# A change to a kernel

A Trainium2 kernel in raw Bass. Each change is traced through the code before it is run; then its result is given, and at the end why.

## The inputs

From the reference program:

~~~python
kernel_name = 'mk_cond_resid_d1_seqx_r2_c37050'
_drawn_inputs = setup_inputs
def setup_inputs(seed: int=0):
    np.random.seed(seed)
    _w = jnp.asarray
    def _rec_inputs():
        import jax
        import jax.numpy as jnp
        _rk = jax.random.key(seed)
        x = 7.22e-05 + 1 * jax.random.normal(jax.random.fold_in(_rk, 1), (8, 512, 1024), jnp.float32)
        _lenS = 512 - jax.random.randint(jax.random.fold_in(_rk, 7), (8,), 0, max(1, 512 // 4) + 1, jnp.int32)
        _lenS2 = 512 - jax.random.randint(jax.random.fold_in(_rk, 8), (8,), 0, max(1, 512 // 4) + 1, jnp.int32)
        cond_2048 = jax.random.bernoulli(jax.random.fold_in(_rk, 11), 0.5063, (8, 1024)).astype(jnp.float32)
        return (x, cond_2048)
    x, cond_2048 = _rec_inputs()
    def _L0_cond_setup():
        import jax, jax.numpy as jnp
        import numpy as np
        NH = 8
        NEG = -1e+30
        key = jax.random.key(seed)
        k1, k2, k3, k4 = jax.random.split(key, 4)
        B, D, T = (4, 512, 1024)
        x = jax.random.normal(k1, (B, D, T), dtype=jnp.float32)
        mask = jax.random.randint(k2, (B, T), 0, 2).astype(jnp.float32)
        lim = float(np.sqrt(6.0 / (D + D)))
        Wq = jax.random.uniform(k3, (D, D), dtype=jnp.float32, minval=-lim, maxval=lim)
        Wo = jax.random.uniform(k4, (D, D), dtype=jnp.float32, minval=-lim, maxval=lim)
        return {'x': x, 'mask': mask, 'Wq': Wq, 'Wo': Wo}
    _L0_cond_all = _L0_cond_setup()
    _L0_cond_in = {k: v for k, v in _L0_cond_all.items() if k in ('Wq', 'Wo')}
    del _L0_cond_all
    return {'x': x, 'cond_2048': cond_2048, 'L0_cond_Wq': _L0_cond_in['Wq'], 'L0_cond_Wo': _L0_cond_in['Wo']}
def setup_inputs(seed=0):
    import zlib
    import numpy as np
    out = dict(_drawn_inputs(seed))
    spreads = {}
    factors = {}
    for name, (base, spread) in spreads.items():
        noise = np.random.default_rng([zlib.crc32(name.encode()), seed]).standard_normal(out[name].shape)
        drawn = base * np.exp(spread * noise) if base else spread * noise
        out[name] = jnp.asarray(drawn.astype(out[name].dtype))
    for name, factor in factors.items():
        out[name] = (out[name] * factor).astype(out[name].dtype)
    return out
~~~

## The kernel

This version passes the check below. Parts that the changes do not touch are left out, as marked.

~~~python
from contextlib import ExitStack
import concourse.bass as bass
from concourse import mybir
F32 = mybir.dt.float32
F32R = mybir.dt.float32r
F16 = mybir.dt.float16
I32 = mybir.dt.int32
U32 = mybir.dt.uint32
ALU = mybir.AluOpType
ACT = mybir.ActivationFunctionType
AX = mybir.AxisListType
P = 128
NB, D, T, NH, DK = 8, 512, 1024, 8, 64
NT = T // P
NC = D // P
NP = NH // 2
SCALE = 1.0 / 8.0
NEG = -1e30
NARROW = 576
QS = 130
class Queues:
    def __init__(self, sems, counts=None):
        self.sems = sems
        self.counts = dict(counts or {})
        self.items = {e: [] for e in ("pe", "act", "dve", "pool", "sp")}
    def put(self, eng, waits, fn, sem=None, inc=1):
        mark = None
        if sem is not None:
            self.counts[sem] = self.counts.get(sem, 0) + inc
            mark = (sem, self.counts[sem])
        self.items[eng].append(([w for w in waits if w is not None], fn, sem, inc))
        return mark
    def run(self, eng, engine, met):
        for waits, fn, sem, inc in self.items[eng]:
            for name, value in waits:
                if met.get(name, 0) < value:
                    engine.wait_ge(self.sems[name], value)
                    met[name] = value
            ins = fn(engine)
# ... lines 40 to 50 stand in the diff
    with ExitStack() as ctx:
        def sb(name, shape, dt, stack=ctx):
            return stack.enter_context(nc.sbuf_tensor(name, shape, dt))
        sems = {n: ctx.enter_context(nc.semaphore("s_" + n)) for n in SEMS}
        G = [ctx.enter_context(nc.psum_tensor(f"G{i}", [P, 1024], F32)) for i in range(2)]
        E = [ctx.enter_context(nc.psum_tensor(f"E{i}", [P, 512], F32)) for i in range(2)]
# ... lines 57 to 82 stand in the diff
        wo_l = sb("wo_l", [P, NC, D], F32R)
        cm = sb("cm", [P, NC, D], F32)
        with ExitStack() as stage:
            wq_f = sb("wq_f", [P, NC, D], F32, stage)
# ... lines 87 to 92 stand in the diff
        k_wq = put("sp", [], lambda e: e.dma_start(wq_f[:, :, :], wqt.rearrange("(c p) o -> p c o", p=P)), "wq", 16)
        k_wo = put("sp", [], lambda e: e.dma_start(wo_f[:, :, :], wot.rearrange("(c p) o -> p c o", p=P)), "wo", 16)
        k_wn = put("sp", [], lambda e: e.dma_start(wn_f[:, :, :], wqn.rearrange("(c p) o -> p c o", p=P)), "wn", 16)
# ... lines 96 to 101 stand in the diff
        k = put("pool", [], lambda e: e.memset(ones16[:, :], 1.0), "c_pool")
        put("pool", [k], lambda e: e.affine_select(out=ident[:, :], in_=ident[:, :], compare_op=ALU.not_equal,
                                                   fill=1.0, base=0, pattern=[[-1, P]], channel_multiplier=1))
        k_const = put("pool", [], lambda e: e.affine_select(
            out=below[:, :], in_=below[:, :], compare_op=ALU.is_ge, fill=1.0, base=0, pattern=[[-1, P]],
            channel_multiplier=1), "c_pool")
        def dve(waits, fn):
# ... lines 109 to 116 stand in the diff
        put("pe", [k_m, k_const], lambda e: e.matmul(G[0][:, 0:64], below[:, :], m16[:, :], start=True, stop=True))
        k_pre = put("pe", [], lambda e: e.matmul(G[1][:, 0:64], ones16[:, :], m16[:, :], start=True, stop=True),
                    "c_pe")
        tot = G[1][:, 0:64].rearrange("p (b t) -> p b t", b=NB)
        k = dve([], lambda e: e.memset(base[:, :, 0:1], 0.0))
        for t in range(NT):
            k = dve([k, k_pre], lambda e, t=t: e.tensor_tensor(base[:, :, t + 1:t + 2], base[:, :, t:t + 1],
                                                               tot[:, :, t:t + 1], ALU.add))
        count = base[:, :, NT:NT + 1].to_broadcast([P, NB, NT])
        k_rank = dve([k], lambda e: e.tensor_tensor(rank[:, :, :], base[:, :, 0:NT],
                                                    G[0][:, 0:64].rearrange("p (b t) -> p b t", b=NB), ALU.add))
        k_keep = dve([], lambda e: e.tensor_tensor(keep[:, :, :], tval[:, :, :], count, ALU.is_lt))
        k_top = dve([], lambda e: e.reduce_max(top[:, :], base[:, :, NT:NT + 1], AX.XY))
        dve([], lambda e: e.tensor_scalar(live[:, :], base[0:1, :, NT], 1.0, None, ALU.max))
        dve([k_keep], lambda e: e.tensor_scalar(drop[:, :, :], keep[:, :, :], -1.0, 1.0, ALU.mult, ALU.add))
        k_flag = dve([k_top], lambda e: e.tensor_copy(flag[:, :], top[:, :]))
        k = dve([k_rank], lambda e: e.tensor_tensor(zpos[:, :, :], tval[:, :, :], rank[:, :, :], ALU.subtract))
# ... lines 134 to 154 stand in the diff
                plans.append(plan(nc, sb, st, Queues(sems, q.counts), "n", narrow, True, locals()))
        with ExitStack() as st:
            plans.append(plan(nc, sb, st, Queues(sems, q.counts), "w", T, False, locals()))
        block = ctx.enter_context(nc.Block())
        def body(name):
            def run(e):
                met = {}
                q.run(name, e, met)
                for sem, value in ready:
                    if met.get(sem, 0) < value:
                        e.wait_ge(sems[sem], value)
                        met[sem] = value
                if len(plans) == 2:
                    n = e.value_load(flag[0:1, 0:1])
                    with e.If(n < narrow + 1):
                        plans[0].run(name, e, dict(met))
                    with e.Else():
                        plans[1].run(name, e, dict(met))
                else:
                    plans[0].run(name, e, dict(met))
            return run
# ... lines 176 to 179 left out
        block.sync(body("sp"))
def interleave(main, side):
    out, s = [], 0
    for i, a in enumerate(main):
        out.append(a)
        upto = (i + 1) * len(side) // len(main)
        out += side[s:upto]
        s = upto
    return out + side[s:]
# ... lines 189 to 198 stand in the diff
    nA = 3 if overlap else 1
    nB2 = 2 if overlap else 1
    nV = 2 if overlap else 1
    nX = 13 if overlap else 8
# ... lines 203 to 222 stand in the diff
    mx = t("mx", [P, 2, NT], F32)
    off = t("off", [1, KW], F32)
    def halves(ps):
        return ps[:, :].rearrange("p (a n) -> p a n", a=2)[:, :, 0:HW]
    def halves_sb(t_):
        return t_[:, :].rearrange("p (a n) -> p a n", a=2)
    g_free = [None, None]
    g_next = [0]
    def g_take():
        i = g_next[0] % 2
        g_next[0] += 1
        return i
    e_free = [None, None]
    e_next = [0]
    p_free = [[None, None] for _ in range(nP)]
    p_next = [0]
    x_out = {}
    x_slot = {}
    k = {}
# ... lines 242 to 266 stand in the diff
        return (b % 2) * 5 + kt if kt < KT else 10 + kt - KT
    def gather(b):
        for kt in range(NT):
            s = slot_of(b, kt)
            k["x", b, kt] = put("pool", [k["idx", b], x_out.get(s)], lambda e, s=s, kt=kt: e.indirect_dma_start(
                out=xs[s][:, :], out_offset=None, in_=xt,
                in_offset=bass.IndirectOffsetOnAxis(ap=idx[:, b, kt:kt + 1], axis=0)), f"x{s}", 16)
# ... lines 274 to 315 stand in the diff
            out=out, out_offset=bass.IndirectOffsetOnAxis(ap=idx[:, b, kt:kt + 1], axis=0),
            in_=xs[s][:, :], in_offset=None), f"o{s}", 16)
    def x_tile(b, kt):
        g = g_take()
        x = xs[slot_of(b, kt)]
        for c in range(NC):
            kk = put("pe", [k["x", b, kt], g_free[g]] if c == 0 else [], lambda e, c=c: e.transpose(
# ... lines 323 to 344 stand in the diff
        g_free[g] = k_v
        hi = QT[:, kt, :, DK:2 * DK]
        k_h = put("act", [k_v, k.get(("tb", b - 1, NH - 1))], lambda e: e.activation(
            hi, v[:, kt, :].rearrange("p (h n) -> p h n", h=NH), ACT.Copy), "q_hi")
        k["q", b] = put("dve", [k_h], lambda e: e.tensor_tensor(
            QT[:, kt, :, 0:DK], v[:, kt, :].rearrange("p (h n) -> p h n", h=NH), hi.bitcast(F32), ALU.subtract),
            "q_lo")
    def ta(b, h):
        n = b * NH + h
        i = n % nA
        g = g_take()
        for kt in range(KT):
            kk = put("pe", [k["q", b], g_free[g]] if kt == 0 else [], lambda e, kt=kt: e.transpose(
                G[g][:, kt * P:(kt + 1) * P], QT[:, kt, h, 0:P].bitcast(F32), ident[:, :]),
                "ta_mm" if kt == KT - 1 else None)
        k_a = put("act", [kk, k.get(("ex", n - nA))], lambda e: e.activation(A[i][:, :], G[g][:, 0:KW], ACT.Copy), "a")
        g_free[g] = k_a
        k["a", n] = k_a
        old = k.get(("ex", n - nA))
        put("sp", [k_a, old], lambda e: e.dma_start(Ap[i][0:DK, :].bitcast(F32), A[i][DK:P, 0:W].bitcast(F32)), f"ap{i}", 16)
        k["ap", n] = put("sp", [], lambda e: e.dma_start(Ap[i][DK:P, :].bitcast(F32), A[i][0:DK, 0:W].bitcast(F32)), f"ap{i}", 16)
        put("sp", [], lambda e: e.dma_start(B1[i][0:DK, :].bitcast(F32), A[i][DK:P, :].bitcast(F32)), f"b1{i}", 16)
        k["b1", n] = put("sp", [k["off"]], lambda e: e.dma_start(B1[i][DK + 1:DK + 2, :].bitcast(F32), off[:, :]),
                         f"b1{i}", 16)
    def mxu(b, h, kt):
        n = b * NH + h
        a = A[n % nA]
        g = g_take()
        for f in range(2):
            kk = put("pe", [k["a", n], g_free[g]] if f == 0 else [], lambda e, f=f: e.matmul(
                G[g][:, 512 * f:512 * f + HW], a[DK:P, kt * P:(kt + 1) * P], a[DK:P, f * HW:(f + 1) * HW],
                start=True, stop=True), "s_mm" if f == 1 else None)
        km = put("dve", [kk], lambda e: e.reduce_max(mx[:, n % 2, kt:kt + 1], halves(G[g]), AX.XY), "mx")
        g_free[g] = km
        if kt == KT - 1:
            k["negm", n] = put("dve", [km], lambda e: e.tensor_scalar(
                QT[:, :, h, 2 * DK:2 * DK + 1], mx[:, n % 2, 0:KT].rearrange("p (t o) -> p t o", o=1), -1.0, None,
                ALU.mult), "negm")
    def tb(b, h):
        n = b * NH + h
        g = g_take()
        for kt in range(KT):
            kk = put("pe", [k["negm", n], k["e1"], g_free[g]] if kt == 0 else [], lambda e, kt=kt: e.transpose(
                G[g][0:DK + 2, kt * P:(kt + 1) * P], QT[:, kt, h, DK:2 * DK + 2].bitcast(F32), ident[:, :]),
                "tb_mm" if kt == KT - 1 else None)
        k["tb", b, h] = kk
        k["b2", n] = put("act", [kk, k.get(("ex", n - nB2))], lambda e: e.activation(
            B2[n % nB2][:, :], G[g][0:DK + 2, 0:W], ACT.Copy), "b2")
        g_free[g] = k["b2", n]
    def exu(b, h, kt):
        n = b * NH + h
        i = n % nA
        s = p_next[0] % nP
        p_next[0] += 1
        for f in range(2):
            w = e_next[0] % 2
            e_next[0] += 1
            put("pe", [k["b2", n], k["b1", n], k["b1row"], e_free[w]], lambda e, f=f, w=w: e.matmul(
                E[w][:, 0:HW], B1[i][:, kt * P:(kt + 1) * P], B2[n % nB2][:, f * HW:(f + 1) * HW],
                start=True, stop=False))
            kk = put("pe", [k["ap", n]], lambda e, f=f, w=w: e.matmul(
# ... lines 406 to 412 stand in the diff
        a = acc[h % 2]
        if kt == 0:
            p_free[s][0] = None
            return
        s0 = k["p", n, 0][0]
        before = k.get(("den_mm", n // 2 - 1)) if kt == 1 else k["acc", n]
        k["acc", n] = put("pool", [ke, before], lambda e: e.tensor_tensor(
            a[:, :], Pb[s][:, :], Pb[s0][:, :] if kt == 1 else a[:, :], ALU.add), "acc")
        if kt == 1:
            p_free[s0][0] = k["acc", n]
        p_free[s][0] = k["acc", n]
    def pvu(b, p, kt, heads):
        for f in range(2):
            for e_ in heads:
# ... lines 427 to 433 stand in the diff
                if last:
                    p_free[s][1] = kk
        k["pv", b] = kk
    def divide(b, p):
        n = b * NP + p
        g = g_take()
        for f in range(2):
            for e_ in range(2):
                kk = put("pe", [k["acc", 2 * n], k["acc", 2 * n + 1], g_free[g]], lambda e, f=f, e_=e_: e.matmul(
# ... lines 443 to 462 stand in the diff
                n += 1
        k["y_mm"] = kk
        x = xs[slot_of(b, kt)]
        k["y", b, kt] = put("dve", [kk, k["xadj", b, kt]], lambda e: e.scalar_tensor_tensor(
# ... lines 467 to 499 stand in the diff
                for kt in range(KT):
                    mxu(b, h, kt)
                tb(b, h)
                for kt in range(KT):
                    exu(b, h, kt)
# ... lines 505 to 565 stand in the diff
    for s in range(nX):
        put("pool", [x_out[s]], lambda e: e.nop())
    return q
def kernel(**inputs):
    import numpy as _np
    import concourse.bacc as _bacc
    from concourse import mybir as _mybir
# ... lines 573 to 575 left out
    wq = _np.asarray(inputs["L0_cond_Wq"])
    wo = _np.asarray(inputs["L0_cond_Wo"])
    arrays = {
        "xt": _np.ascontiguousarray(x.transpose(0, 2, 1)).reshape(NB * T, D),
        "maskp": _np.ascontiguousarray(mask.reshape(NB, NT, P).transpose(2, 0, 1)).reshape(P, NB * NT),
        "wqt": _np.ascontiguousarray(wq.T),
        "wot": _np.ascontiguousarray(wo.T),
        "wqn": _np.ascontiguousarray(wq),
    }
    nc = _bacc.Bacc("TRN2", target_bir_lowering=False, num_devices=1)
    args = [nc.dram_tensor(n, a.shape, _mybir.dt.from_np(a.dtype), kind="ExternalInput").ap()
            for n, a in arrays.items()]
    args.append(nc.dram_tensor("out", (NB * T, D), _mybir.dt.float32, kind="ExternalOutput").ap())
# ... lines 589 to 592 left out
~~~

## The check

Each version is built for the chip and then run in the instruction-level simulator with its race detector on. The run must end, and the outputs must be finite and agree with the reference within bounds. A version can fail by a data race, a semaphore race, a deadlock, NaN or inf, wrong values, a read of memory that it has not written, or a refusal by the build. The simulator fills memory that was never written with NaN and refuses most reads of bytes that still belong to an earlier tile. The race detector takes semaphore waits and drains, with what follows from them, as order. Queue order serves between TensorE's matmuls and transposes, except in the row-tile case below; on another engine it does not order a compute instruction's write after an earlier compute instruction's read, whatever the distance. It also counts as data races, when nothing orders them, two engines on one PSUM bank and 32-partition quadrant, reads included; two matmuls from different row tiles of one tiling mode into one bank and quadrant; and two Pool instructions in which different Q7 cores both read or both write the same 16 partitions, the cores being counted from each operand's start partition. A wait on an engine's compute instruction covers its earlier compute instructions. Most reads of SBUF or PSUM bytes last written under another tensor's name are refused, padding included.

## Change 1, to the kernel above

~~~diff
--- before.py
+++ after.py
@@ -40,11 +40,12 @@
             if sem is not None:
                 ins.then_inc(self.sems[sem], inc)
 SEMS = ["wq", "wo", "wn", "mk", "c_pool", "c_dve", "c_pe", "c_act",
-        "oh", "oh_mm", "idx_mm", "idx", "xsum", "xbar_mm", "xbar", "const_mm", "const", "xadj",
+        "place", "idx", "xsum", "xbar_mm", "xbar", "const_mm", "const", "xadj",
         "xt_mm", "xt_hi", "xt_lo", "q_mm", "v", "q_hi", "q_lo",
         "ta_mm", "a", "s_mm", "mx", "negm", "tb_mm", "b2", "e_mm", "exp", "acc", "pv", "den_mm",
-        "off", "rd", "ctx", "ctx_hi", "ctx_lo", "y_mm", "y"]
+        "off", "den", "num", "rd", "ctx", "ctx_hi", "ctx_lo", "y_mm", "y"]
 SEMS += [f"ap{i}" for i in range(3)] + [f"b1{i}" for i in range(3)]
+SEMS += [f"pl{i}" for i in range(NB)]
 SEMS += [f"x{i}" for i in range(13)] + [f"o{i}" for i in range(13)]
 def attention_kernel(nc: bass.Bass, xt: bass.AP, maskp: bass.AP, wqt: bass.AP, wot: bass.AP,
                      wqn: bass.AP, out: bass.AP, narrow: int = NARROW):
@@ -57,26 +58,15 @@
         O = ctx.enter_context(nc.psum_tensor("O", [P, 1024], F32))
         ident = sb("ident", [P, P], F32)
         ones = sb("ones", [P, P], F32)
-        below = sb("below", [P, P], F16)
-        ones16 = sb("ones16", [P, P], F16)
-        iota_i = sb("iota_i", [P, 64], I32)
-        tval = sb("tval", [P, NB, NT], F32)
-        tval16 = sb("tval16", [P, NB, NT], F16)
+        place = sb("place", [P, NB, NT], I32)
+        token = sb("token", [P, NB, NT], I32)
+        order_d = nc.dram_tensor("order", (NB * T, 1), I32, kind="Internal").ap()
         row16 = sb("row16", [P, T], F16)
-        m0 = sb("m0", [P, NB * NT], F32)
-        m = sb("m", [P, NB, NT], F32)
-        m16 = sb("m16", [P, NB * NT], F16)
-        base = sb("base", [P, NB, NT + 1], F32)
-        rank = sb("rank", [P, NB, NT], F32)
-        zpos = sb("zpos", [P, NB, NT], F32)
-        pos = sb("pos", [P, NB, NT], F32)
         keep = sb("keep", [P, NB, NT], F32)
         drop = sb("drop", [P, NB, NT], F32)
-        top = sb("top", [P, 1], F32)
         flag = sb("flag", [P, 1], I32)
         live = sb("live", [1, NB], F32)
-        oh = sb("oh", [P, T], F16)
-        idx = sb("idx", [P, NB, NT], U32)
+        idx = sb("idx", [P, NB, NT], I32)
         wq_h = sb("wq_h", [P, NC, D], F32R)
         wq_l = sb("wq_l", [P, NC, D], F32R)
         wo_h = sb("wo_h", [P, NC, D], F32R)
@@ -87,6 +77,20 @@
             wo_f = sb("wo_f", [P, NC, D], F32, stage)
             wn_f = sb("wn_f", [P, NC, D], F32, stage)
             rowi = sb("rowi", [P, T], I32, stage)
+            below = sb("below", [P, P], F16, stage)
+            ones16 = sb("ones16", [P, P], F16, stage)
+            iota_i = sb("iota_i", [P, 64], I32, stage)
+            tval = sb("tval", [P, NB, NT], F32, stage)
+            first = sb("first", [P, NB, NT], I32, stage)
+            place2 = sb("place2", [P, NB, NT], I32, stage)
+            m0 = sb("m0", [P, NB * NT], F32, stage)
+            m = sb("m", [P, NB, NT], F32, stage)
+            m16 = sb("m16", [P, NB * NT], F16, stage)
+            base = sb("base", [P, NB, NT + 1], F32, stage)
+            rank = sb("rank", [P, NB, NT], F32, stage)
+            zpos = sb("zpos", [P, NB, NT], F32, stage)
+            pos = sb("pos", [P, NB, NT], F32, stage)
+            top = sb("top", [P, 1], F32, stage)
         q = Queues(sems)
         put = q.put
         k_mk = put("sp", [], lambda e: e.dma_start(m0[:, :], maskp), "mk", 16)
@@ -96,6 +100,8 @@
         put("pool", [], lambda e: e.iota(iota_i[:, :], pattern=[[0, NB], [P, NT]], base=0, channel_multiplier=1))
         k_iota = put("pool", [], lambda e: e.iota(rowi[:, :], pattern=[[1, T]], base=0, channel_multiplier=0),
                      "c_pool")
+        put("pool", [], lambda e: e.iota(first[:, :, :], pattern=[[T, NB], [0, NT]], base=0, channel_multiplier=0))
+        put("pool", [], lambda e: e.iota(token[:, :, :], pattern=[[T, NB], [P, NT]], base=0, channel_multiplier=1))
         put("pool", [], lambda e: e.memset(ident[:, :], 0.0))
         put("pool", [], lambda e: e.memset(below[:, :], 0.0))
         put("pool", [], lambda e: e.memset(ones[:, :], 1.0))
@@ -109,8 +115,6 @@
             return put("dve", waits, fn, "c_dve")
         k_row = dve([k_iota], lambda e: e.tensor_copy(row16[:, :], rowi[:, :]))
         dve([k_iota], lambda e: e.tensor_copy(tval[:, :, :], iota_i[:, :].rearrange("p (b t) -> p b t", b=NB)))
-        k_tval = dve([k_iota], lambda e: e.tensor_copy(tval16[:, :, :],
-                                                       iota_i[:, :].rearrange("p (b t) -> p b t", b=NB)))
         dve([k_mk], lambda e: e.tensor_scalar(m[:, :, :].rearrange("p b t -> p (b t)"), m0[:, :], 0.0, None,
                                               ALU.not_equal))
         k_m = dve([k_mk], lambda e: e.tensor_scalar(m16[:, :], m0[:, :], 0.0, None, ALU.not_equal))
@@ -134,21 +138,13 @@
         k = dve([k], lambda e: e.tensor_tensor(zpos[:, :, :], zpos[:, :, :], count, ALU.add))
         k = dve([k], lambda e: e.tensor_tensor(pos[:, :, :], rank[:, :, :], zpos[:, :, :], ALU.subtract))
         k = dve([k], lambda e: e.tensor_tensor(pos[:, :, :], pos[:, :, :], m[:, :, :], ALU.mult))
-        k_pos = dve([k], lambda e: e.tensor_tensor(pos[:, :, :], pos[:, :, :], zpos[:, :, :], ALU.add))
-        for name, src, hi, lo, key in (("q", wq_f, wq_h, wq_l, k_wq), ("o", wo_f, wo_h, wo_l, k_wo)):
-            k = put("act", [key], lambda e, src=src, hi=hi: e.activation(hi[:, :, :], src[:, :, :], ACT.Copy), "c_act")
-            k_w = dve([k, key], lambda e, src=src, hi=hi, lo=lo: e.tensor_tensor(
-                lo[:, :, :], src[:, :, :], hi[:, :, :].bitcast(F32), ALU.subtract))
-        k_cms = [k_pre, k_pre]
-        for d in range(NC):
-            for c in range(NC):
-                k_cmm = put("pe", [k_wn, k_wo, k_cms[d % 2]], lambda e, d=d, c=c: e.matmul(
-                    O[:, 512 * (d % 2):512 * (d % 2) + 512], wn_f[:, c, d * P:(d + 1) * P], wo_f[:, c, :],
-                    start=c == 0, stop=c == NC - 1), "c_pe")
-            k_cm = put("act", [k_cmm], lambda e, d=d: e.activation(cm[:, d, :], O[:, 512 * (d % 2):512 * (d % 2) + 512],
-                                                                  ACT.Copy), "c_act")
-            k_cms[d % 2] = k_cm
-        ready = [k_w, k_cm, k_pos, k_tval, k_row, k_keep, k_flag, k_const, k_rank]
+        k = dve([k], lambda e: e.tensor_tensor(place[:, :, :], pos[:, :, :], zpos[:, :, :], ALU.add))
+        dve([k], lambda e: e.tensor_scalar(place2[:, :, :], place[:, :, :], 7, None, ALU.logical_shift_right))
+        k = dve([k], lambda e: e.tensor_scalar(place[:, :, :], place[:, :, :], P - 1, 3, ALU.bitwise_and,
+                                               ALU.logical_shift_left))
+        k = dve([k], lambda e: e.tensor_tensor(place[:, :, :], place[:, :, :], place2[:, :, :], ALU.add))
+        k_pos = dve([k, k_const], lambda e: e.tensor_tensor(place[:, :, :], place[:, :, :], first[:, :, :], ALU.add))
+        ready = [k_pos, k_row, k_keep, k_flag, k_const, k_rank]
         plans = []
         if narrow:
             with ExitStack() as st:
@@ -189,10 +185,10 @@
 def plan(nc, sb, stack, q, tag, W, overlap, env):
     put = q.put
     G, E, O = env["G"], env["E"], env["O"]
-    ident, ones, live, idx, oh = env["ident"], env["ones"], env["live"], env["idx"], env["oh"]
-    pos, row16, tval16, keep, drop = env["pos"], env["row16"], env["tval16"], env["keep"], env["drop"]
+    ident, ones, live, idx = env["ident"], env["ones"], env["live"], env["idx"]
+    row16, keep, drop, place, token, order_d = (env[n] for n in ("row16", "keep", "drop", "place", "token", "order_d"))
     wq_h, wq_l, wo_h, wo_l, cm = env["wq_h"], env["wq_l"], env["wo_h"], env["wo_l"], env["cm"]
-    xt, out = env["xt"], env["out"]
+    xt, out, wq_f, wo_f, wn_f = (env[n] for n in ("xt", "out", "wq_f", "wo_f", "wn_f"))
     KT = -(-W // P)
     KW = KT * P
     HW = W // 2
@@ -203,20 +199,22 @@
     nP = 10 if overlap else 3
     def t(name, shape, dt):
         return sb(f"{tag}_{name}", shape, dt, stack)
-    V = [t(f"V{i}", [P, KT, D], F32) for i in range(nV)]
+    Pb = [t(f"P{i}", [P, W], F32) for i in range(nP)]
     ctx_h = t("ctx_h", [P, NP, KW], F32R)
     ctx_l = t("ctx_l", [P, NP, KW], F32R)
+    V = [t(f"V{i}", [P, KT, D], F32) for i in range(nV)]
     xs = [t(f"xs{i}", [P, D], F32) for i in range(nX)]
-    xh = t("xh", [P, NC, P], F32R)
-    xl = t("xl", [P, NC, P], F32R)
+    nT = 2 if overlap else 1
+    xhs = [t(f"xh{i}", [P, NC, P], F32R) for i in range(nT)]
+    xls = [t(f"xl{i}", [P, NC, P], F32R) for i in range(nT)]
     QT = t("QT", [P, KT, NH, QS], F32R)
     A = [t(f"A{i}", [P, KW], F32R) for i in range(nA)]
     Ap = [t(f"Ap{i}", [P, W], F32R) for i in range(nA)]
     B1 = [t(f"B1{i}", [DK + 2, KW], F32R) for i in range(nA)]
     B2 = [t(f"B2{i}", [DK + 2, W], F32R) for i in range(nB2)]
-    Pb = [t(f"P{i}", [P, W], F32) for i in range(nP)]
     acc = [t(f"acc{i}", [P, W], F32) for i in range(2)]
     rd = t("rd", [P, W], F32)
+    cf = t("cf", [P, W], F32)
     const = t("const", [P, D], F32)
     xsum = t("xsum", [P, D], F32)
     xbar = t("xbar", [P, D], F32)
@@ -242,25 +240,33 @@
     for i in range(nA):
         k["b1row"] = put("dve", [], lambda e, i=i: e.memset(B1[i][DK:DK + 1, :].bitcast(F32), 1.0), "c_dve")
     k["e1"] = put("dve", [], lambda e: e.memset(QT[:, :, :, 2 * DK + 1].bitcast(F32), 1.0), "c_dve")
-    if KW > W:
-        k["pad"] = put("dve", [], lambda e: e.memset(ctx_h[:, :, W:KW].bitcast(F32), 0.0), "c_dve")
-        k["pad"] = put("dve", [], lambda e: e.memset(ctx_l[:, :, W:KW].bitcast(F32), 0.0), "c_dve")
+    def split_weights(src, hi, lo, key):
+        kh = put("act", [key], lambda e: e.activation(hi[:, :, :], src[:, :, :], ACT.Copy), "c_act")
+        return put("dve", [kh], lambda e: e.tensor_tensor(lo[:, :, :], src[:, :, :], hi[:, :, :].bitcast(F32),
+                                                         ALU.subtract), "c_dve")
+    def both_weights():
+        ke = [None, None]
+        for d in range(NC):
+            for c in range(NC):
+                kk = put("pe", [env["k_wn"], env["k_wo"], ke[d % 2]], lambda e, d=d, c=c: e.matmul(
+                    O[:, 512 * (d % 2):512 * (d % 2) + 512], wn_f[:, c, d * P:(d + 1) * P], wo_f[:, c, :],
+                    start=c == 0, stop=c == NC - 1), "c_pe" if c == NC - 1 else None)
+            ke[d % 2] = k["cm"] = put("act", [kk], lambda e, d=d: e.activation(
+                cm[:, d, :], O[:, 512 * (d % 2):512 * (d % 2) + 512], ACT.Copy), "c_act")
+    def weights():
+        k["wq"] = split_weights(wq_f, wq_h, wq_l, env["k_wq"])
+        k["wo"] = split_weights(wo_f, wo_h, wo_l, env["k_wo"])
+        both_weights()
+        if KW > W:
+            put("dve", [k["cm"]], lambda e: e.memset(ctx_h[:, :, W:KW].bitcast(F32), 0.0))
+            k["pad"] = put("dve", [], lambda e: e.memset(ctx_l[:, :, W:KW].bitcast(F32), 0.0), "c_dve")
     def order(b):
-        g = g_take()
         for tt in range(NT):
-            k_oh = put("dve", [k.get("oh_mm")], lambda e, tt=tt: e.tensor_scalar(
-                oh[:, :], row16[:, :], pos[:, b, tt:tt + 1], None, ALU.is_equal), "oh")
-            for j in range(NT):
-                ws = [k_oh, g_free[g]] if j == 0 else []
-                last = j == NT - 1
-                def mm(e, tt=tt, j=j):
-                    return e.matmul(G[g][:, j:j + 1], oh[:, j * P:(j + 1) * P], tval16[:, b, tt:tt + 1],
-                                    start=tt == 0 and j == 0, stop=tt == NT - 1, skip_group_check=True)
-                kk = put("pe", ws, mm, "oh_mm" if last else None)
-            k["oh_mm"] = kk
-        k["idx", b] = put("dve", [k["oh_mm"]], lambda e: e.tensor_scalar(
-            idx[:, b, :], G[g][:, 0:NT], float(b * T), None, ALU.add), "idx")
-        g_free[g] = k["idx", b]
+            kk = put("pool", [], lambda e, tt=tt: e.indirect_dma_start(
+                out=order_d, out_offset=bass.IndirectOffsetOnAxis(ap=place[:, b, tt:tt + 1], axis=0),
+                in_=token[:, b, tt:tt + 1], in_offset=None), f"pl{b}", 16)
+        k["idx", b] = put("sp", [kk], lambda e: e.dma_start(
+            idx[:, b, :], order_d[b * T:(b + 1) * T, 0:1].rearrange("(p t) o -> p (t o)", p=P)), "idx", 16)
     def slot_of(b, kt):
         if not overlap:
             return kt
@@ -274,42 +280,38 @@
     def off_row(b):
         k["off"] = put("dve", [k.get(("b1", b * NH - 1))], lambda e: e.tensor_scalar(
             off[:, :], row16[0:1, 0:KW], live[:, b:b + 1], NEG, ALU.is_ge, ALU.mult), "off")
-    def mean(b):
-        ks = k.get("xbar_mm")
-        for kt in range(1, NT):
-            first = xs[slot_of(b, 0)] if kt == 1 else xsum
-            ks = put("dve", [ks, k["x", b, 0], k["x", b, kt]], lambda e, kt=kt, first=first: e.tensor_tensor(
-                xsum[:, :], first[:, :], xs[slot_of(b, kt)][:, :], ALU.add), "xsum")
-        k["xsum"] = ks
-    def const_row(b):
+    def mean(b, kt):
+        before = k.get("xbar_mm") if kt == 1 else k["xsum"]
+        first = xs[slot_of(b, 0)] if kt == 1 else xsum
+        k["xsum"] = put("dve", [before, k["x", b, 0], k["x", b, kt]], lambda e: e.tensor_tensor(
+            xsum[:, :], first[:, :], xs[slot_of(b, kt)][:, :], ALU.add), "xsum")
+    def mean_column(b):
         g = g_take()
         for c in range(NC):
-            kk = put("pe", [k["xsum"], g_free[g]] if c == 0 else [], lambda e, c=c, g=g: e.matmul(
+            kk = put("pe", [k["xsum"], g_free[g]] if c == 0 else [], lambda e, c=c: e.matmul(
                 G[g][:, c * P:(c + 1) * P], xsum[:, c * P:(c + 1) * P], ones[:, :], start=True, stop=True),
                 "xbar_mm" if c == NC - 1 else None)
         k["xbar_mm"] = kk
-        k_xb = put("act", [kk, k.get("const_mm")], lambda e, g=g: e.activation(
+        k["xbar"] = g_free[g] = put("act", [kk, k.get("const_mm")], lambda e: e.activation(
             xbar[:, :], G[g][:, 0:D], ACT.Copy, scale=1.0 / T), "xbar")
-        g_free[g] = k_xb
+    def const_row(b):
         g = g_take()
         for c in range(NC):
-            kk = put("pe", [k_xb, g_free[g]] if c == 0 else [], lambda e, c=c, g=g: e.matmul(
+            kk = put("pe", [k["xbar"], k["cm"], g_free[g]] if c == 0 else [], lambda e, c=c: e.matmul(
                 G[g][:, 0:D], xbar[:, c * P:(c + 1) * P], cm[:, c, :], start=c == 0, stop=c == NC - 1),
                 "const_mm" if c == NC - 1 else None)
         k["const_mm"] = kk
-        k["const"] = put("act", [kk, k.get(("xadj", b - 1, NT - 1))], lambda e, g=g: e.activation(
+        k["const"] = g_free[g] = put("act", [kk, k.get(("xadj", b - 1))], lambda e: e.activation(
             const[:, :], G[g][:, 0:D], ACT.Copy), "const")
-        g_free[g] = k["const"]
-    def adjust(b):
-        for kt in list(range(KT, NT)) + list(range(KT)):
-            x = xs[slot_of(b, kt)]
-            k["xadj", b, kt] = put("dve", [k["const"], k["x", b, kt], k["xsum"], k.get(("xt_mm", b, kt))],
-                                   lambda e, x=x, kt=kt: e.scalar_tensor_tensor(
-                out=x[:, :], in0=const[:, :], scalar=drop[:, b, kt:kt + 1], in1=x[:, :], op0=ALU.mult, op1=ALU.add),
-                "xadj")
-        k["xadj", b, NT - 1] = k["xadj", b, KT - 1]
-        for kt in range(KT, NT):
-            store(b, kt, k["xadj", b, NT - 1])
+    def adjust(b, kt):
+        x = xs[slot_of(b, kt)]
+        kk = put("dve", [k["const"], k["x", b, kt], k["xsum"], k.get(("xt_mm", b, kt))],
+                 lambda e: e.scalar_tensor_tensor(
+            out=x[:, :], in0=const[:, :], scalar=drop[:, b, kt:kt + 1], in1=x[:, :], op0=ALU.mult, op1=ALU.add),
+            "xadj")
+        k["xadj", b, kt] = k["xadj", b] = kk
+        if kt >= KT:
+            store(b, kt, kk)
     def store(b, kt, key):
         s = slot_of(b, kt)
         x_out[s] = put("pool", [key], lambda e: e.indirect_dma_start(
@@ -323,22 +325,23 @@
                 G[g][:, c * P:(c + 1) * P], x[:, c * P:(c + 1) * P], ident[:, :]),
                 "xt_mm" if c == NC - 1 else None)
         k["xt_mm", b, kt] = kk
-        k_h = put("act", [kk, k.get("q_mm")], lambda e: e.activation(
+        xh, xl = xhs[kt % nT], xls[kt % nT]
+        k_h = put("act", [kk, k.get(("q_mm", kt % nT))], lambda e: e.activation(
             xh[:, :, :], G[g][:, 0:D].rearrange("p (c n) -> p c n", c=NC), ACT.Copy), "xt_hi")
-        k["xt_lo"] = put("dve", [k_h], lambda e: e.tensor_tensor(
+        k["xt_lo", b, kt] = g_free[g] = put("dve", [k_h], lambda e: e.tensor_tensor(
             xl[:, :, :], G[g][:, 0:D].rearrange("p (c n) -> p c n", c=NC), xh[:, :, :].bitcast(F32), ALU.subtract),
             "xt_lo")
-        g_free[g] = k["xt_lo"]
     def q_tile(b, kt):
         g = g_take()
         n = 0
+        xh, xl = xhs[kt % nT], xls[kt % nT]
         for c in range(NC):
             for xx, ww in ((xh, wq_h), (xl, wq_h), (xh, wq_l)):
-                kk = put("pe", [k["xt_lo"], g_free[g]] if n == 0 else [], lambda e, c=c, xx=xx, ww=ww, n=n: e.matmul(
+                kk = put("pe", [k["xt_lo", b, kt], k["wq"], g_free[g]] if n == 0 else [], lambda e, c=c, xx=xx, ww=ww, n=n: e.matmul(
                     G[g][:, 0:D], xx[:, c, :], ww[:, c, :], start=n == 0, stop=n == 11),
                     "q_mm" if n == 11 else None)
                 n += 1
-        k["q_mm"] = kk
+        k["q_mm", kt % nT] = kk
         v = V[b % nV]
         k_v = put("act", [kk, k.get(("pv", b - nV))], lambda e: e.activation(
             v[:, kt, :], G[g][:, 0:D], ACT.Copy, scale=keep[:, b, kt:kt + 1]), "v")
@@ -406,7 +409,7 @@
                 E[w][:, 0:HW], A[i][:, kt * P:(kt + 1) * P], Ap[i][:, f * HW:(f + 1) * HW],
                 start=False, stop=True), "e_mm")
             k["ex", n] = kk
-            ke = put("act", [kk] + (p_free[s] if f == 0 else []), lambda e, f=f, w=w: e.activation(
+            ke = put("act", [kk, k["cm"], k["wq"], k["wo"]] + (p_free[s] if f == 0 else []), lambda e, f=f, w=w: e.activation(
                 Pb[s][:, f * HW:(f + 1) * HW], E[w][:, 0:HW], ACT.Exp, scale=SCALE), "exp")
             e_free[w] = ke
         k["p", n, kt] = (s, ke)
@@ -427,7 +430,7 @@
                 n = b * NH + 2 * p + e_
                 s, ke = k["p", n, kt]
                 last = f == 1
-                kk = put("pe", [ke, k.get(("ctx", b * NP + p - 1)) if kt == 0 else None],
+                kk = put("pe", [ke, k.get(("num", b * NP + p - 1)) if kt == 0 else None],
                          lambda e, f=f, e_=e_, s=s: e.matmul(
                     O[DK * e_:DK * (e_ + 1), 512 * f:512 * f + HW], V[b % nV][:, kt, (2 * p + e_) * DK:(2 * p + e_ + 1) * DK],
                     Pb[s][:, f * HW:(f + 1) * HW], start=kt == 0, stop=kt == KT - 1), "pv" if last else None)
@@ -443,20 +446,35 @@
                     G[g][DK * e_:DK * (e_ + 1), 512 * f:512 * f + HW], ones[:, 0:DK], acc[e_][:, f * HW:(f + 1) * HW],
                     start=True, stop=True), "den_mm" if f and e_ else None)
         k["den_mm", n] = kk
-        kr = put("dve", [kk, k.get("ctx_lo")], lambda e: e.reciprocal(halves_sb(rd), halves(G[g])), "rd")
-        g_free[g] = kr
-        k["ctx", n] = put("dve", [kr, k["pv", b]], lambda e: e.tensor_tensor(
-            halves_sb(rd), halves(O), halves_sb(rd), ALU.mult), "ctx")
-        kh = put("act", [k["ctx", n], k.get("y_mm")], lambda e: e.activation(ctx_h[:, p, 0:W], rd[:, :], ACT.Copy),
+        k["den_g", n] = g
+    def den_out(b, p):
+        n = b * NP + p
+        g, kk = k["den_g", n], k["den_mm", n]
+        k["den"] = put("act", [kk, k.get("ctx")], lambda e: e.activation(halves_sb(rd), halves(G[g]), ACT.Copy), "den")
+        g_free[g] = k["den"]
+    def num_out(b, p):
+        n = b * NP + p
+        k["num", n] = put("act", [k["pv", b], k.get("ctx_lo")], lambda e: e.activation(
+            halves_sb(cf), halves(O), ACT.Copy), "num")
+    def invert(i):
+        w = W // 4
+        k["rd"] = put("dve", [k["den"]], lambda e: e.reciprocal(rd[:, i * w:(i + 1) * w], rd[:, i * w:(i + 1) * w]),
+                      "rd")
+    def scale(b, p):
+        n = b * NP + p
+        k["ctx"] = put("dve", [k["rd"], k["num", n]], lambda e: e.tensor_tensor(cf[:, :], cf[:, :], rd[:, :], ALU.mult),
+                       "ctx")
+    def split_ctx(b, p):
+        kh = put("act", [k["ctx"], k.get("y_mm")], lambda e: e.activation(ctx_h[:, p, 0:W], cf[:, :], ACT.Copy),
                  "ctx_hi")
         k["ctx_lo"] = put("dve", [kh], lambda e: e.tensor_tensor(
-            ctx_l[:, p, 0:W], rd[:, :], ctx_h[:, p, 0:W].bitcast(F32), ALU.subtract), "ctx_lo")
+            ctx_l[:, p, 0:W], cf[:, :], ctx_h[:, p, 0:W].bitcast(F32), ALU.subtract), "ctx_lo")
     def y_tile(b, kt):
         g = g_take()
         n = 0
         for p in range(NP):
             for cc, ww in ((ctx_h, wo_h), (ctx_l, wo_h), (ctx_h, wo_l)):
-                kk = put("pe", [k["ctx_lo"], k.get("pad"), g_free[g]] if n == 0 else [],
+                kk = put("pe", [k["ctx_lo"], k["wo"], k.get("pad"), g_free[g]] if n == 0 else [],
                          lambda e, p=p, cc=cc, ww=ww, n=n: e.matmul(
                     G[g][:, 0:D], cc[:, p, kt * P:(kt + 1) * P], ww[:, p, :], start=n == 0, stop=n == 11),
                     "y_mm" if n == 11 else None)
@@ -467,33 +485,31 @@
             out=x[:, :], in0=G[g][:, 0:D], scalar=keep[:, b, kt:kt + 1], in1=x[:, :], op0=ALU.mult, op1=ALU.add),
             "y")
         g_free[g] = k["y", b, kt]
-    def run(tasks):
-        for f in tasks:
-            f()
-    def prep_tasks(b):
-        out_ = []
-        for kt in range(KT):
-            out_.append(lambda kt=kt: x_tile(b, kt))
-            out_.append(lambda kt=kt: q_tile(b, kt))
-        return out_
-    def ex_tasks(b, h):
-        ts = []
-        for kt in range(KT):
-            ts.append(lambda kt=kt: exu(b, h, kt))
-            if h % 2 and kt:
-                ts.append(lambda kt=kt: pvu(b, h // 2, kt - 1, (0, 1)))
-        return ts
+    def finish(b, p):
+        return [lambda i=i: invert(i) for i in range(4)] + [lambda: scale(b, p), lambda: split_ctx(b, p)]
     def store_all(b):
         for kt in range(KT):
             store(b, kt, k["y", b, kt])
+    def run(*tasks):
+        for f in tasks:
+            if isinstance(f, list):
+                run(*f)
+            elif f is not None:
+                f()
     if not overlap:
+        weights()
         for b in range(NB):
             order(b)
             gather(b)
-            mean(b)
-            run(prep_tasks(b))
+            for kt in range(1, NT):
+                mean(b, kt)
+            for kt in range(KT):
+                x_tile(b, kt)
+                q_tile(b, kt)
+            mean_column(b)
             const_row(b)
-            adjust(b)
+            for kt in range(NT):
+                adjust(b, kt)
             off_row(b)
             for h in range(NH):
                 ta(b, h)
@@ -505,61 +521,88 @@
                     pvu(b, h // 2, kt, (h % 2,))
                 if h % 2:
                     divide(b, h // 2)
+                    den_out(b, h // 2)
+                    num_out(b, h // 2)
+                    run(finish(b, h // 2))
             for kt in range(KT):
                 y_tile(b, kt)
             store_all(b)
     else:
+        assert KT == 5
         order(0)
         gather(0)
-        mean(0)
-        run(prep_tasks(0))
+        weights()
+        x_tile(0, 0)
+        for kt in range(KT):
+            if kt + 1 < KT:
+                x_tile(0, kt + 1)
+            q_tile(0, kt)
         off_row(0)
         ta(0, 0)
+        ta(0, 1)
         for kt in range(KT):
             mxu(0, 0, kt)
         tb(0, 0)
-        pending = []
+        order(1)
+        left = []
         for b in range(NB):
+            more = b + 1 < NB
             for h in range(NH):
-                main = ex_tasks(b, h)
-                side = []
-                if h < NH - 1:
-                    side.append(lambda: ta(b, h + 1))
-                    side += [lambda kt=kt: mxu(b, h + 1, kt) for kt in range(KT)]
-                if h % 2 == 0 and (b or h):
-                    pb, pp = (b, h // 2 - 1) if h else (b - 1, NP - 1)
-                    if h:
-                        pvu(pb, pp, KT - 1, (0, 1))
-                        divide(pb, pp)
-                if h == 1:
-                    if pending:
-                        run(pending)
-                        pending = []
+                def ex(kt):
+                    return lambda: exu(b, h, kt)
+                def pv(kt):
+                    return lambda: pvu(b, (h - 1) // 2, kt, (0, 1))
+                mxs = [lambda kt=kt: mxu(b, h + 1, kt) for kt in range(KT)] if h < NH - 1 else []
+                slack = []
+                if h == NH - 1:
+                    slack += finish(b, (h - 3) // 2)
+                elif h % 2 and h > 1:
+                    slack += finish(b, (h - 3) // 2)[0:2]
+                elif h > 2:
+                    slack += finish(b, (h - 4) // 2)[2:]
+                if h < 2:
+                    slack += [lambda kt=kt: mean(b, kt) for kt in (range(1, 5) if h == 0 else range(5, NT))]
+                if 3 <= h < 7:
+                    slack += [lambda kt=kt: adjust(b, kt) for kt in (NT - 1 - 2 * (h - 3), NT - 2 - 2 * (h - 3))]
+                if h == 2 and b:
+                    store_all(b - 1)
+                if h == 5 and more:
+                    gather(b + 1)
+                if h == 6 and b + 2 < NB:
+                    order(b + 2)
+                def mxi(i):
+                    return [mxs[i] if i < len(mxs) else None, slack.pop(0) if slack and i < 3 else None]
+                next_ta = (lambda: ta(b, h + 2)) if h < NH - 2 else None
+                next_tb = (lambda: tb(b, h + 1)) if h < NH - 1 else None
                 if h == 0:
-                    side.insert(0, lambda: const_row(b))
-                if h == 2:
-                    adjust(b)
-                if h == 3 and b + 1 < NB:
-                    side.append(lambda: order(b + 1))
-                if h == 4 and b + 1 < NB:
-                    gather(b + 1)
-                if h == 6 and b + 1 < NB:
-                    mean(b + 1)
-                if h == NH - 1 and b + 1 < NB:
-                    side = prep_tasks(b + 1)
-                run(interleave(main, side))
-                if h < NH - 1:
-                    tb(b, h + 1)
-            pvu(b, NP - 1, KT - 1, (0, 1))
-            divide(b, NP - 1)
-            ys = [lambda kt=kt: y_tile(b, kt) for kt in range(KT)]
-            if b + 1 < NB:
+                    run(ex(0), mxi(0), left[0:1], mxi(1), ex(1), mxi(2), mxi(3), ex(2), mxi(4), left[1:2], next_ta,
+                        ex(3), next_tb, left[2:], ex(4), slack)
+                elif h % 2 == 0:
+                    run(ex(0), mxi(0), mxi(1), pv(3), mxi(2), ex(1), mxi(3), pv(4), mxi(4), ex(2),
+                        lambda: mean_column(b) if h == 2 else None, next_ta,
+                        lambda: divide(b, h // 2 - 1), next_tb, ex(3), lambda: const_row(b) if h == 2 else None,
+                        ex(4), lambda: den_out(b, h // 2 - 1), slack)
+                elif h < NH - 1:
+                    run(ex(0), mxi(0), lambda: num_out(b, (h - 3) // 2) if h > 1 else None, ex(1), mxi(1), pv(0),
+                        mxi(2), ex(2), mxi(3), pv(1), mxi(4), ex(3), next_ta, ex(4), next_tb, pv(2), slack)
+                else:
+                    def xt_(kt):
+                        return (lambda: x_tile(b + 1, kt)) if more else None
+                    def qt_(kt):
+                        return (lambda: q_tile(b + 1, kt)) if more else None
+                    fin = finish(b, NP - 1)
+                    run(xt_(0), ex(0), lambda: num_out(b, NP - 2), slack[0:1], ex(1), slack[1:2], xt_(1), pv(0),
+                        ex(2), slack[2:3], pv(1), ex(3), slack[3:4], qt_(0), ex(4), slack[4:5], pv(2), xt_(2), pv(3),
+                        slack[5:], pv(4), qt_(1), lambda: divide(b, NP - 1),
+                        lambda: den_out(b, NP - 1), xt_(3), lambda: num_out(b, NP - 1), fin[0:2], qt_(2), xt_(4),
+                        fin[2:4], qt_(3), fin[4:5], qt_(4), fin[5:])
+            ys = [lambda kt=kt, b=b: y_tile(b, kt) for kt in range(KT)]
+            if more:
+                m0 = [lambda kt=kt: mxu(b + 1, 0, kt) for kt in range(KT)]
                 off_row(b + 1)
-                ta(b + 1, 0)
-                run(interleave([lambda kt=kt: mxu(b + 1, 0, kt) for kt in range(KT)], ys[:KT - 1]))
-                tb(b + 1, 0)
-                ys[KT - 1]()
-                pending = [lambda b=b: store_all(b)]
+                run(ys[0], lambda: ta(b + 1, 0), ys[1], m0[0:2], lambda: ta(b + 1, 1), m0[2:4], ys[2], m0[4:], ys[3],
+                    lambda: tb(b + 1, 0))
+                left = ys[4:]
             else:
                 run(ys)
                 store_all(b)
~~~

### Trace

1. Hunks in order.
- SEMS: drops `oh`, `oh_mm`, `idx_mm`; adds `place`, `den`, `num`, `pl0..7`.
- Persistent tensors: `place`, `token` and DRAM `order_d` are new, and `idx` becomes I32. Small prologue tensors move into `stage`, with new `first` and `place2`.
- Prologue: two Pool iotas are added, and DVE integer arithmetic makes `place`. Weight work leaves the prologue and `ready`.
- Plan tensors: `Pb` goes first, `V` after `ctx_l`; `xh`/`xl` become lists; `cf` is added.
- `weights()`, a scatter-based `order`, and per-tile `mean`, `mean_column`, `const_row`, `adjust`.
- `divide` splits into `divide`, `den_out`, `num_out`, `invert`, `scale`, `split_ctx`.
- The schedule of the overlapped plan is rewritten.

2. Space, narrow plan (W=576, KW=640).
- Persistent: 512+512+256+256+2048+256+256+32+32+256 = 4416, plus five 8192-byte weights, 45376 bytes.
- Plan: Pb 23040, ctx 20480, V 20480, xs 26624, xh/xl 8192, QT 20800, A 7680, Ap 6912, B1 7680, B2 4608, acc 4608, rd and cf 4608, const/xsum/xbar 6144, mx 64, off 2560, sum 164480.
- The total is 209856. The Trainium skill's SBUF page gives about 208 KiB usable, so about 3,000 bytes remain. It fits.

3. Does the plan overwrite `stage` before `weights()` reads it? Stage holds 24576 bytes of weights, 4096 of `rowi` and about 3.3 KB of small tensors, ending near 32000. Narrow `Pb` covers 0..23040 and `ctx_h` 23040..33280; the rest lies beyond. `Pb` is written by `put("act", [kk, k["cm"], k["wq"], k["wo"]] ...`, and the pad memset waits `k["cm"]`. `k["wq"]` and `k["wo"]` come from the last readers of `wq_f` and the split of `wo_f`, and `cm` from an ACT copy after the last matmul on `wn_f`. The small tensors are finished by `ready`. In the wide plan, `ctx_h` and `ctx_l` are written only after `exu`. This closes.

4. The `place` values. For pos = 128t+p, `place` is 8p+t plus b*1024. The load `"(p t) o -> p (t o)"` puts row 8p+t in `idx[p, b, t]`, the token at position 128t+p. `pl{b}` reaches 8*16 = 128 before the sync load, and `gather(b)` waits on `idx`. `order(1)` comes after `gather(0)` on Pool, which waited for `idx` 16, so the second increment cannot meet that wait. The values are right.

5. The order of the `place` instructions on DVE. Let v be the count after `place = pos + zpos`.
- `dve([k], ... place2 ... place >> 7)` waits v, reads `place`, and its mark v+1 is thrown away.
- `k = dve([k], ... place & 127 << 3)` also waits only v and writes `place`.

Does anything order this write after the read by the preceding instruction? Both sit on DVE, and the check says queue order there does not put a write after an earlier read. The only wait is v, already met by the reader. The older code does wait in such a place: `adjust`, which writes `xs` after `mean` read it on DVE, lists `k["xsum"]`. This pair is unordered: a data race in the prologue, met on every run.

6. The accumulators. `exu` with kt == 1 has `before = k.get(("den_mm", n // 2 - 1))` and writes `acc[h % 2]` on Pool. For b=0, h=2, n=2, so the key is `("den_mm", 0)`, set in `divide(0, 0)`. The even-h row emits `ex(0), ... ex(1), ... ex(2), ... next_ta, lambda: divide(b, h // 2 - 1)`. When `ex(1)` is traced, `divide(0, 0)` has not been called, so `before` is None. Pool then writes `acc[0]` for head 2 after waiting only for its `exp`, whose Pb slots (0 and 1) are no barrier against `divide`. The denominator matmuls of pair 0 read `acc[0]` later in the PE queue, after `ex(2)`'s matmuls. They wait `k["acc", 0]` and `k["acc", 1]`, which bound only the earlier writes. Could another wait hold Pool? `p_free` of those slots names the accumulation and value matmuls of pair 0, never `den_mm`. Pool's write and PE's read are therefore unordered. The same holds at h=4 and 6 and in each batch. At odd h, `divide` has already run, and for h=0 it ran at the end of h=7. So this is a second data race, and the denominator may also be that of another head.

7. The G buffers around `divide` at h=2. `divide` takes G[i] and leaves `g_free[i]` at its previous value. `next_tb` takes the other one, and `const_row` takes G[i] again, before `den_out(b, 0)` is emitted after `ex(4)`. The matmul of `const_row` thus waits on a stale `g_free[i]` and overwrites `G[i][:, 0:512]`, where `den_out` then reads the denominators. ACT meets the `const` copy first in its queue, after `const_mm`, and only later `den_out`. Nothing orders PE's write after a read that comes later, and the values would be constant rows. At h=4 and 6 only `next_tb` falls between, which takes the other buffer. At h=7 `den_out` follows `divide` at once. One faulty place per batch.

8. Remaining places. `pv(0)` of a pair waits `num` of the preceding pair; `num_out` is emitted before it at h=3, 5 and 7, and at h=7 for the next batch, so O is safe. Pb slots: heads 0 and 1 use 0..9; head 2 kt 0..2 needs value matmuls emitted at h=1, and `pv(3)`, `pv(4)` precede `ex(3)`, `ex(4)`. No cycle is found there. `cf` is written by `num_out` after `ctx_lo`, and `rd` by `den_out` after `ctx`; the last `invert` mark covers the four parts. `xh`/`xl` slots wait `("q_mm", kt % 2)`, which covers the earlier use. These close.

9. Weighing. No build refusal or deadlock was found: space closes with about 3,000 bytes to spare, and the new operands are SBUF, PSUM or DRAM ones on engines that can reach them. Three unordered pairs remain: the write of `place` beside the read for `place2`, met first and certain on every run; Pool's write of `acc[0]` against the denominator matmuls; and `const_row` overwriting G before `den_out`. The last two also threaten the values, but they too are accesses that nothing orders, and the race detector is on. The forecast is a data race.

Verdict before the run: it fails with a data race (chance of passing: 3 in 100).

### Result

The version failed with a data race.

~~~text
RaceCondition: Single-core race (core 0)
READ(n_acc0) without proper synchronization with prior op WRITE(n_acc0) which is Pool instruction #49, but this READ is only synchronized with Pool instructions through #47.
Prior Instruction I-25417 :  PL TensorTensor wait:S[s_acc]>=9 out=[dt.float32@n_acc0_set:[[576, 128], [1, 576]]] in=[dt.float32@n_P2_set:[[576, 128], [1, 576]], dt.float32@n_acc0_set:[[576, 128], [1, 576]]] op=AluOpType.add  update:S[s_acc]++1
Current Instruction I-398 :  PE Matmult wait:S[s_xbar]>=1 out=[dt.float32@G1_set:[[1024, 64], [1, 288]]] in=[dt.float32@n_acc0_set:[[576, 128], [1, 288]], dt.float32@ones_set:[[128, 128], [1, 64]]] start_tensor_calc=True stop_tensor_calc=True tile_size=(128, 64) tile_position=(0, 0) 
~~~

## Trying a fix

Step 6: the Pool write that reads `n_P2` and waits `s_acc` 9 is head 2's kt 2 addition, #49. The first matmul of `divide(0, 0)`, into `G1`, knows only Pool #47. Additions must follow `den_mm`. Steps 5 and 7 name two further gaps, mended too.

~~~diff
--- before.py
+++ after.py
@@ -140,5 +140,5 @@
         k = dve([k], lambda e: e.tensor_tensor(pos[:, :, :], pos[:, :, :], m[:, :, :], ALU.mult))
         k = dve([k], lambda e: e.tensor_tensor(place[:, :, :], pos[:, :, :], zpos[:, :, :], ALU.add))
-        dve([k], lambda e: e.tensor_scalar(place2[:, :, :], place[:, :, :], 7, None, ALU.logical_shift_right))
+        k = dve([k], lambda e: e.tensor_scalar(place2[:, :, :], place[:, :, :], 7, None, ALU.logical_shift_right))
         k = dve([k], lambda e: e.tensor_scalar(place[:, :, :], place[:, :, :], P - 1, 3, ALU.bitwise_and,
                                                ALU.logical_shift_left))
@@ -414,4 +414,9 @@
             e_free[w] = ke
         k["p", n, kt] = (s, ke)
+        if not (overlap and h and h % 2 == 0 and kt < 3):
+            add_up(b, h, kt)
+    def add_up(b, h, kt):
+        n = b * NH + h
+        s, ke = k["p", n, kt]
         a = acc[h % 2]
         if kt == 0:
@@ -581,6 +586,7 @@
                     run(ex(0), mxi(0), mxi(1), pv(3), mxi(2), ex(1), mxi(3), pv(4), mxi(4), ex(2),
                         lambda: mean_column(b) if h == 2 else None, next_ta,
-                        lambda: divide(b, h // 2 - 1), next_tb, ex(3), lambda: const_row(b) if h == 2 else None,
-                        ex(4), lambda: den_out(b, h // 2 - 1), slack)
+                        lambda: divide(b, h // 2 - 1), [lambda kt=kt: add_up(b, h, kt) for kt in range(3)],
+                        next_tb, ex(3), lambda: den_out(b, h // 2 - 1),
+                        lambda: const_row(b) if h == 2 else None, ex(4), slack)
                 elif h < NH - 1:
                     run(ex(0), mxi(0), lambda: num_out(b, (h - 3) // 2) if h > 1 else None, ex(1), mxi(1), pv(0),
~~~

At heads 2, 4 and 6 the additions for kt 0 to 2 are now emitted after `divide`, so `before` finds `den_mm`. `den_out` sets `g_free` before `const_row` takes that buffer, and `scale` of the preceding pair is already emitted. Each wait names a mark emitted earlier, so no cycle arises. Pb slots return two heads later, and no space is added. The remaining risk is a fault in the new schedule or the DRAM scatter that the first race hid. Chance of passing: 80 in 100.

The patched version passed the check.

The pass confirms the combined patch in the simulator only, as it was not run on a chip. It cures the `acc` fault: the additions now find `den_mm`. Moving `den_out` closes step 7's gap, and the `place2` wait adds the order of step 5; neither was tested alone. Given up: at heads 2, 4 and 6 the first additions may no longer precede the denominator matmuls, and `den_out` now precedes the last tile's `exp` on ACT.

## Why change 1 failed

A wait taken from a dictionary exists only if its mark was stored when the waiting instruction was traced: `put` drops None. That follows from `Queues.put`.

Before the change, `divide(pb, pp)` was called before the tasks of the next even head ran, so `before` held the mark.

A chip could be harmed: the Trainium skill's architecture page says the engines synchronize only through semaphores, so the denominators could include sums of another head.

The trace in hindsight. The forecast was right, but its top-ranked cause was wrong; step 6, ranked second, is the reported fault.

Step 5 is false in "met on every run", and step 9 in "met first and certain on every run". The plans start only after the wait on `k_pos` in `ready`, so the failing run had passed the `place` lines before it stopped at `n_acc0`. Why the pair was not reported is not printed.

Step 9 is also false where it counts `const_row` and `den_out` among the unordered pairs. On ACT the `const` copy waits for `const_mm` and precedes `den_out`, so the overwriting matmuls are ordered before the read: that gap gives wrong values, not a data race.

Step 7 stands in the code, though no run reported it. The patched version closes it by tracing `den_out` before `const_row`. The space sums of steps 2 and 3 recount correctly.

To carry over. When a software pipeline is reordered and waits come from a dictionary by `k.get`, check for each buffer reuse that no other wait orders that the reader's mark is already stored when the next writer is traced, since a missing key silently drops the wait.
